# A change to a kernel

A Trainium2 kernel in raw Bass. Each change is traced through the code before it is run; then its result is given, and at the end why.

## The inputs

From the reference program:

~~~python
kernel_name = 'mk_cond_resid_d2_seqx_r4_254f24'
~~~

The reference program's inputs, by name, type and shape:

~~~text
x: float32 [32, 256, 256]
cond_1024: float32 [32, 256]
L0_cond_weight_matrix: float32 [512, 256]
L0_cond_W_proj: float32 [256, 256]
L0_cond_b_proj: float32 [256]
L1_cond_Wq1: float32 [256, 256]
L1_cond_bq1: float32 [256]
L1_cond_Wq2: float32 [256, 256]
L1_cond_bq2: float32 [256]
L1_cond_Wk1: float32 [256, 256]
L1_cond_bk1: float32 [256]
L1_cond_Wk2: float32 [256, 256]
L1_cond_bk2: float32 [256]
L1_cond_Wv: float32 [512, 256]
L1_cond_bv: float32 [256]
L1_cond_alpha: float32 []
~~~

## The kernel

This version passes the check below. Lines that stand in the diff are not repeated here, as marked.

~~~python
from contextlib import ExitStack
import concourse.bass as bass
from concourse import mybir
ALU = mybir.AluOpType
ACT = mybir.ActivationFunctionType
AX = mybir.AxisListType
# ... lines 7 to 13 stand in the diff
    SCALE = float(D) ** -0.5
    assert DT == 2 and ST == 2 and B % 2 == 0 and B >= 6
    BROW = {n: i for i, n in enumerate(("bp", "bq1", "bk1", "bq2", "bk2", "bv"))}
    x_rows = x.rearrange("b (p t) d -> b p (t d)", t=ST)
    out_rows = out.rearrange("b (p t) d -> b p (t d)", t=ST)
    with ExitStack() as ctx:
        def sb(name, shape, dt=F32):
            return ctx.enter_context(nc.sbuf_tensor(name, shape, dt))
        def ps(name, shape):
            return ctx.enter_context(nc.psum_tensor(name, shape, F32))
        def sem(name):
            return ctx.enter_context(nc.semaphore(name))
        we_in = sb("we_in", [P, DT, D])
        wu_in = sb("wu_in", [P, DT, D])
        wp_in = sb("wp_in", [P, DT, D])
        wq1_in = sb("wq1_in", [P, DT, D])
        wk1_in = sb("wk1_in", [P, DT, D])
# ... lines 31 to 38 stand in the diff
        ones = sb("ones", [P, P])
        wT = sb("wT", [P, DT, D])
        w_nat = sb("w_nat", [P, DT, D])
        g1T = sb("g1T", [P, DT, D])
        g2T = sb("g2T", [P, DT, D])
        m_h = sb("m_h", [P, DT, D], F32R)
        m_l = sb("m_l", [P, DT, D], F32R)
        zw_h = sb("zw_h", [P, DT, 2 * D], F32R)
        zw_l = sb("zw_l", [P, DT, 2 * D], F32R)
        condT = sb("condT", [P, DT, B])
        warm = sb("warm", [P, 2])
        biasT = sb("biasT", [P, DT, len(BROW)])
        uT = sb("uT", [P, DT, B])
        rT = sb("rT", [P, DT, B])
        aT = sb("aT", [P, DT, B])
        kappaT = sb("kappaT", [P, DT, B])
        a_kappa = sb("a_kappa", [P, DT, B])
        gT = sb("gT", [P, B, DT])
        q1T = sb("q1T", [P, DT, B])
        q1_k1 = sb("q1_k1", [P, DT, B])
        cT = sb("cT", [P, DT, B])
        rowT = sb("rowT", [P, DT, B])
        w_row = sb("w_row", [B, D])
        row = sb("row", [B, D])
        rows_flat = sb("rows_flat", [33, B, D])
        row_all = sb("row_all", [P, B, D])
        w_all = sb("w_all", [P, B, D])
        a_kappa_col = sb("a_kappa_col", [P, B])
        a1_neg = sb("a1_neg", [P, B])
        a1_diff = sb("a1_diff", [P, B])
        a1_exp = sb("a1_exp", [P, B])
        a1_sum = sb("a1_sum", [P, B])
        a1_rec = sb("a1_rec", [P, B])
        alpha_p1 = sb("alpha_p1", [P, B])
# ... lines 73 to 78 stand in the diff
        t_l = sb("t_l", [P, DT, S], F32R)
        v_h = sb("v_h", [P, ST, D], F32R)
        v_l = sb("v_l", [P, ST, D], F32R)
        x_w = sb("x_w", [P, ST, D])
        shift = sb("shift", [P, 2, ST])
        neg_max = sb("neg_max", [P, ST])
        neg_top = sb("neg_top", [P, ST])
        exp_bias = sb("exp_bias", [P, ST])
        e_nat = sb("e_nat", [P, ST, S])
        den = sb("den", [P, ST])
        r_den = sb("r_den", [P, ST])
        a_nat = sb("a_nat", [P, ST, S])
# ... lines 91 to 125 stand in the diff
        m_ps = t_ps
        def pieces(bank):
            flat = bank[:].rearrange("p t n -> p (t n)")
# ... lines 129 to 137 stand in the diff
            return slice(i, i + 1) if isinstance(i, int) else bass.ds(i, 1)
        def bias_of(name, t):
            return biasT[:, t, BROW[name]:BROW[name] + 1]
        block = ctx.enter_context(nc.Block())
        WARM_UP = 16
        RUNS = [(0, 4), (4, 18), (18, B)]
        @block.sync
# ... lines 145 to 164 stand in the diff
            sp.wait_ge(prep_sb["w_row"], 1)
            sp.dma_start(rows_flat[32:33], w_row[:]).then_inc(w_moved, 16)
            load(2, 0)
            sp.wait_ge(prep_sb["row"], 1)
            sp.dma_start(rows_flat[0:1], row[:]).then_inc(row_moved, 16)
            load(3, 1)
            load(4, 0)
            store(0, 0)
            with sp.Fori(2, B - 4, 2) as i:
                for n in range(2):
                    load(i + (n + 3), (n + 1) % 2)
                    store(i + (n - 1), (n + 1) % 2)
            for i in range(B - 4, B):
                if i + 3 < B:
                    load(i + 3, (i + 1) % 2)
                store(i - 1, (i + 1) % 2)
            for s in range(ST):
                sp.wait_ge(o_done, B + s)
                sp.dma_start(out_rows[B - 1][:, s * D:(s + 1) * D], o_sb[:, 1, s, :]).then_inc(o_stored[1], 16)
            sp.wait_ge(o_stored[0], 16 * (B // 2))
            sp.wait_ge(o_stored[1], 16 * (B // 2 + ST - 1))
        @block.gpsimd
        def _(pool):
            nc.gpsimd.memset(ident[:], 0.0).then_inc(eye_zero, 1)
            pool.wait_ge(eye_zero, 1)
            nc.gpsimd.affine_select(out=ident[:], in_=ident[:], compare_op=ALU.not_equal, fill=1.0,
                                    base=0, pattern=[[-1, P]], channel_multiplier=1).then_inc(eye_made, 1)
            nc.gpsimd.memset(eye[:], 0.0).then_inc(eye_zero, 1)
            pool.wait_ge(eye_zero, 2)
# ... lines 194 to 205 stand in the diff
            def weight_product(dst, lhs, rhs):
                for t in range(DT):
                    for c in range(DT):
                        last = mm(dst[:, t, :], lhs[:, c, t * P:(t + 1) * P], rhs[:, c, :], start=(c == 0), stop=(c == DT - 1))
                return last
            def vector_product(dst, terms):
                for t in range(DT):
                    steps = [(w[:, c, t * P:(t + 1) * P], vT[:, c, :]) for w, vT in terms for c in range(DT)]
                    for n, (w, vT) in enumerate(steps):
                        last = mm(dst[:, t, :], w, vT, start=(n == 0), stop=(n == len(steps) - 1))
                return last
            def feature_sum(dst, products):
# ... lines 218 to 245 stand in the diff
            pe.wait_ge(ld["wq2"], 16)
            weight_product(g1_ps, wq2_in, wT).then_inc(prep_pe["g1"], 1)
            pe.wait_ge(prep_sb["u"], 1)
            pe.wait_ge(ld["wu"], 16)
# ... lines 250 to 257 stand in the diff
            pe.wait_ge(prep_sb["g1"], 1)
            pe.wait_ge(prep_sb["g2"], 1)
            weight_product(m_ps, g1T, g2T).then_inc(prep_pe["m"], 1)
            pe.wait_ge(prep_sb["a_kappa"], 1)
            for c in range(DT):
                last = mm(w_ps, kappaT[:, c, :], g1T[:, c, :], start=(c == 0), stop=(c == DT - 1))
            last.then_inc(prep_pe["w_row"], 1)
            vector_product(g_ps, [(g2T, aT)])
            pe.wait_ge(prep_sb["products"], 1)
            feature_sum(a_kappa_ps, a_kappa).then_inc(prep_pe["g"], 1)
            def split_product(dst, l_h, l_l, r_h, r_l, first=True):
                steps = [(l, r, c) for c in range(2) for l, r in ((l_h, r_h), (l_h, r_l), (l_l, r_h))]
                for n, (l, r, c) in enumerate(steps):
                    last = mm(dst, l(c), r(c), start=(first and n == 0), stop=(n == len(steps) - 1), skip_group_check=True)
                return last
            def queries(slot):
                for e in range(DT):
                    c0 = slice(e * P, (e + 1) * P)
                    last = split_product(t_ps[:, e, :], lambda c: m_h[:, c, c0], lambda c: m_l[:, c, c0],
                                         lambda c: x_h[:, slot, c, :], lambda c: x_l[:, slot, c, :])
                last.then_inc(t_done, 1)
            def scores(slot):
                for s in range(ST):
                    c0 = slice(s * P, (s + 1) * P)
                    last = split_product(s_ps[:, s, :], lambda c: t_h[:, c, c0], lambda c: t_l[:, c, c0],
                                         lambda c: x_h[:, slot, c, :], lambda c: x_l[:, slot, c, :])
                last.then_inc(s_done, 1)
            def values(slot, s):
                c0 = slice(s * P, (s + 1) * P)
                return split_product(vo_ps[:, slot, s, :], lambda c: x_h[:, slot, c, c0], lambda c: x_l[:, slot, c, c0],
                                     lambda c: zw_h[:, c, :], lambda c: zw_l[:, c, :])
            def mix(slot):
                for s in range(ST):
                    c0 = slice(s * P, (s + 1) * P)
                    last = split_product(vo_ps[:, slot, s, D:2 * D], lambda c: a_h[:, c, c0], lambda c: a_l[:, c, c0],
                                         lambda c: v_h[:, c, :], lambda c: v_l[:, c, :], first=False)
                last.then_inc(av_done, 1)
            def a_transpose():
                for k in range(ST):
                    for s in range(ST):
                        last = nc.tensor.transpose(at_ps[:, k, s * P:(s + 1) * P], a_nat[:, s, k * P:(k + 1) * P], ident[:])
                last.then_inc(at_done, 1)
            def step(i, slot, but=()):
                other = 1 - slot
                pe.wait_ge(tl_done, i + 1)
                scores(slot)
                if "o" not in but:
# ... lines 305 to 311 stand in the diff
                mix(other)
# ... lines 313 to 327 stand in the diff
            pe.wait_ge(tl_done, 1)
            scores(0)
            pe.wait_ge(prep_sb["w_row"], 1)
            pe.wait_ge(ld["wq1"], 16)
            vector_product(q1_ps, [(wq1_in, condT)])
            pe.wait_ge(ld["wk1"], 16)
            vector_product(k1_ps, [(wk1_in, condT)])
            vector_product(c_ps, [(wv_in[:, 0], condT), (wv_in[:, 1], rT)]).then_inc(prep_pe["heads"], 1)
            for n in ("zh", "zl", "wh", "wl"):
                pe.wait_ge(prep_sb[n], 1)
# ... lines 338 to 344 stand in the diff
            for c in range(DT):
                last = nc.tensor.transpose(row_ps[:, c * P:(c + 1) * P], rowT[:, c, :], ident[:])
            last.then_inc(prep_pe["row"], 1)
# ... lines 348 to 360 stand in the diff
            values(1, 0)
            values(1, 1).then_inc(v_done, 1)
            pe.wait_ge(vl_done, B - 1)
            pe.wait_ge(al_done, B - 1)
            mix(0)
            pe.wait_ge(a_done, B)
            for k in range(ST):
                for s in range(ST):
                    last = nc.tensor.transpose(tail_ps[k][:, s * P:(s + 1) * P], a_nat[:, s, k * P:(k + 1) * P], ident[:])
                last.then_inc(at_done, 1)
            pe.wait_ge(vl_done, B)
            for k in range(ST):
                pe.wait_ge(al_done, B + k)
                for s in range(ST):
                    c0 = slice(s * P, (s + 1) * P)
                    for n, (a, v) in enumerate(((a_h, v_last_h), (a_h, v_last_l), (a_l, v_last_h))):
                        last = mm(vo_ps[:, 1, s, D:2 * D], a[:, k, c0], v[:, k, :], start=False,
                                  stop=(k == ST - 1 and n == 2), skip_group_check=True)
                    if k == ST - 1:
                        last.then_inc(av_done, 1)
# ... lines 381 to 396 stand in the diff
            activation(warm[:, 1:2], ident[:, 0:1], ACT.Exp)
            act.wait_ge(prep_sb["wnat"], 1)
# ... lines 399 to 406 stand in the diff
                    last = activation(t_h[:, e, :], t_ps[:, e, :], ACT.Identity, bias=gT[:, i, e:e + 1])
                last.then_inc(th_done, 1)
            def exponent(i):
                act.wait_ge(bias_done, i + 1)
                for s in range(ST):
                    last = activation(e_nat[:, s, :], s_ps[:, s, :], ACT.Exp, bias=exp_bias[:, s:s + 1],
                                      accum_out=den[:, s:s + 1])
                last.then_inc(e_done, 1)
            def normalise(i):
                act.wait_ge(rden_done, i + 1)
                for s in range(ST):
# ... lines 418 to 433 stand in the diff
            act.wait_ge(prep_sb["sums"], 1)
            activation(a1_exp[:], a1_diff[:], ACT.Exp).then_inc(prep_sb["a1_exp"], 1)
            act.wait_ge(prep_sb["p1_columns"], 1)
            normalise(0)
            t_high(1)
# ... lines 439 to 447 stand in the diff
                normalise(i)
                if "x" not in but:
                    t_high(i + 1)
            step(1, 1)
            with act.Fori(2, B - 2, 2) as i:
                step(i, 0)
                step(i + 1, 1)
            step(B - 2, 0)
            step(B - 1, 1, ("x",))
            act.wait_ge(v_done, B)
            copy(v_last_h, vo_ps[:, 1, :, 0:D]).then_inc(vh_done, 1)
            for k in range(ST):
                act.wait_ge(at_done, B + k)
                copy(a_h[:, k, :], tail_ps[k]).then_inc(ah_done, 1)
        @block.vector
        def _(dve):
# ... lines 464 to 472 stand in the diff
                    last = stt(out=t_l[:, e, :], in0=t_ps[:, e, :], scalar=gT[:, i, e:e + 1],
                               in1=t_h[:, e, :].bitcast(F32), op0=ALU.add, op1=ALU.subtract)
                last.then_inc(tl_done, 1)
            def a_low(i):
                dve.wait_ge(ah_done, i + 1)
                low(a_l[:], at_ps[:], a_h[:]).then_inc(al_done, 1)
            def v_low(i, slot):
                dve.wait_ge(vh_done, i + 1)
                low(v_l[:], vo_ps[:, slot, :, 0:D], v_h[:]).then_inc(vl_done, 1)
            def shifts(i, slot):
                dve.wait_ge(x_loaded[slot], (i - slot) * 8 + 16)
                for s in range(ST):
                    last = stt(out=x_w[:, s, :], in0=x_nat[:, slot, s, :], scalar=1.0, in1=w_all[:, one(i), :].rearrange("p o n -> p (o n)"),
                               op0=ALU.mult, op1=ALU.mult, accum_out=shift[:, slot, s:s + 1])
                last.then_inc(shift_done, 1)
            def maximum(i):
                dve.wait_ge(s_done, i + 1)
                nc.vector.tensor_reduce(neg_max[:], s_ps[:], AX.X, ALU.max, negate=True).then_inc(max_done, 1)
            def exponent_bias(i, slot):
                dve.wait_ge(shift_done, i + 1)
                dve.wait_ge(max_done, i + 1)
                stt(out=neg_top[:], in0=neg_max[:], scalar=a_kappa_col[:, one(i)], in1=shift[:, slot, :],
                    op0=ALU.subtract, op1=ALU.subtract).then_inc(top_done, 1)
                dve.wait_ge(top_done, i + 1)
                stt(out=exp_bias[:], in0=neg_top[:], scalar=a_kappa_col[:, one(i)], in1=shift[:, slot, :],
                    op0=ALU.add, op1=ALU.add).then_inc(bias_done, 1)
            def denominator(i):
                dve.wait_ge(e_done, i + 1)
                nc.vector.reciprocal(r_den[:], den[:]).then_inc(rden_done, 1)
            def output(j, slot, wait=True):
                dve.wait_ge(av_done, j + 1)
                if wait:
                    dve.wait_ge(o_stored[slot], (j - slot) * 8)
# ... lines 506 to 513 stand in the diff
            dve.wait_ge(prep_pe["rT"], 1)
            nc.vector.tensor_copy(rT[:], rT_ps).then_inc(prep_sb["rT"], 1)
# ... lines 516 to 527 stand in the diff
            low(m_l[:], m_ps[:], m_h[:]).then_inc(prep_sb["ml"], 1)
            dve.wait_ge(prep_pe["g"], 1)
# ... lines 530 to 536 stand in the diff
            shifts(0, 0)
            maximum(0)
            dve.wait_ge(prep_sb["g"], 1)
            exponent_bias(0, 0)
            dve.wait_ge(prep_pe["heads"], 1)
            for t in range(DT):
                last = ts(q1T[:, t, :], q1_ps[:, t, :], bias_of("bq1", t), None, ALU.add)
            last.then_inc(prep_sb["q1"], 1)
            for t in range(DT):
                ts(cT[:, t, :], c_ps[:, t, :], bias_of("bv", t), None, ALU.add)
            dve.wait_ge(prep_sb["q1"], 1)
            for t in range(DT):
                last = stt(out=q1_k1[:, t, :], in0=k1_ps[:, t, :], scalar=bias_of("bk1", t), in1=q1T[:, t, :],
                           op0=ALU.add, op1=ALU.mult)
            last.then_inc(prep_sb["heads"], 1)
            denominator(0)
            dve.wait_ge(prep_pe["sums"], 1)
            ts(a1_neg[:], a1_ps, -SCALE, None, ALU.mult).then_inc(prep_sb["a1_neg"], 1)
            dve.wait_ge(prep_sb["a1_neg"], 1)
            stt(out=a1_diff[:], in0=a1_ps, scalar=SCALE, in1=a1_neg[:], op0=ALU.mult, op1=ALU.add)\
                .then_inc(prep_sb["sums"], 1)
            dve.wait_ge(prep_sb["a1_exp"], 1)
            ts(a1_sum[:], a1_exp[:], float(S), None, ALU.mult).then_inc(prep_sb["a1_sum"], 1)
            dve.wait_ge(prep_sb["a1_sum"], 1)
            nc.vector.reciprocal(a1_rec[:], a1_sum[:]).then_inc(prep_sb["a1_rec"], 1)
            dve.wait_ge(prep_sb["a1_rec"], 1)
            dve.wait_ge(ld["alpha"], 16)
            stt(out=alpha_p1[:], in0=a1_exp[:], scalar=alpha_in[:], in1=a1_rec[:], op0=ALU.mult, op1=ALU.mult)\
                .then_inc(prep_sb["alpha_p1"], 1)
            dve.wait_ge(prep_sb["alpha_p1"], 1)
            ts(neg_alpha_p1[:], alpha_p1[:], -1.0, None, ALU.mult)
            ts(a_row_sum[:], alpha_p1[:], -float(S), 1.0, ALU.mult, ALU.add).then_inc(prep_sb["p1_columns"], 1)
            dve.wait_ge(prep_sb["p1_columns"], 1)
            for t in range(DT):
                last = tt(cT[:, t, :], cT[:, t, :], a_row_sum[:], ALU.mult)
            last.then_inc(prep_sb["c_scaled"], 1)
            dve.wait_ge(prep_sb["c_scaled"], 1)
            tt(rowT[:], cT[:], rT[:], ALU.add).then_inc(prep_sb["rowT"], 1)
            dve.wait_ge(prep_pe["row"], 1)
            nc.vector.tensor_copy(row[:], row_ps).then_inc(prep_sb["row"], 1)
            t_low(1)
# ... lines 578 to 585 stand in the diff
                denominator(i)
                if "x" not in but:
                    shifts(i + 1, 1 - slot)
                if "row" in but:
                    dve.wait_ge(row_spread, 1)
                output(i - 1, 1 - slot, "first" not in but)
                if "x" not in but:
                    t_low(i + 1)
            step(1, 1, ("first", "row"))
            step(2, 0, ("first",))
            dve.wait_ge(w_spread, len(RUNS))
            step(3, 1)
            dve.wait_ge(row_spread, len(RUNS))
            with dve.Fori(4, B - 2, 2) as i:
                step(i, 0)
                step(i + 1, 1)
            step(B - 2, 0)
            step(B - 1, 1, ("x",))
            dve.wait_ge(vh_done, B)
            low(v_last_l, vo_ps[:, 1, :, 0:D], v_last_h).then_inc(vl_done, 1)
            for k in range(ST):
                dve.wait_ge(ah_done, B + k)
                low(a_l[:, k, :], tail_ps[k], a_h[:, k, :]).then_inc(al_done, 1)
            dve.wait_ge(o_stored[1], (B - 2) * 8)
# ... lines 610 to 618 stand in the diff
    from concourse import mybir as _mybir
    from concourse.bass_utils import run_bass_kernel_spmd as _run
# ... lines 621 to 627 stand in the diff
        args.append(nc.dram_tensor(f"in_{name}", a.shape, _mybir.dt.from_np(a.dtype), kind="ExternalInput").ap())
    out = nc.dram_tensor("out_0", arrays["in_x"].shape, _mybir.dt.float32, kind="ExternalOutput").ap()
    build(nc, *args, out)
    r = _run(nc, [arrays], core_ids=[0])
    return r.results[0]["out_0"]
~~~

## The check

Each version is built for the chip and then run in the instruction-level simulator with its race detector on. The run must end, and the outputs must be finite and agree with the reference within bounds. A version can fail by a data race, a semaphore race, a deadlock, NaN or inf, wrong values, a read of memory that it has not written, or a refusal by the build. The simulator fills memory that was never written with NaN and refuses most reads of bytes that still belong to an earlier tile.

## Change 1, to the kernel above

~~~diff
--- before.py
+++ after.py
@@ -7,7 +7,7 @@
 F32 = mybir.dt.float32
 F32R = mybir.dt.float32r
 P = 128
-def build(nc, x, cond, Wul, Wp, Wq1, Wq2, Wk1, Wk2, Wv, alpha, biases, out):
+def build(nc, x, Wul, Wp, Wq1, Wq2, Wk1, Wk2, Wv, alpha, x_columns, we_columns, cond_columns, bias_columns, out):
     B, S, D = x.shape
     DT = D // P
     ST = S // P
@@ -31,8 +31,7 @@
         wq2_in = sb("wq2_in", [P, DT, D])
         wk2_in = sb("wk2_in", [P, DT, D])
         wv_in = sb("wv_in", [P, 2, DT, D])
-        cond_in = sb("cond_in", [B, D])
-        bias_in = sb("bias_in", [len(BROW), D])
+        weT_in = sb("weT_in", [P, DT, D])
         alpha_in = sb("alpha_in", [P, 1])
         ident = sb("ident", [P, P])
         eye = sb("eye", [P, DT, D])
@@ -73,6 +72,7 @@
         neg_alpha_p1 = sb("neg_alpha_p1", [P, B])
         a_row_sum = sb("a_row_sum", [P, B])
         x_nat = sb("x_nat", [P, 2, ST, D])
+        x_col = sb("x_col", [P, 2, DT, S])
         x_h = sb("x_h", [P, 2, DT, S], F32R)
         x_l = sb("x_l", [P, 2, DT, S], F32R)
         t_h = sb("t_h", [P, DT, S], F32R)
@@ -91,35 +91,36 @@
         a_h = sb("a_h", [P, ST, S], F32R)
         a_l = sb("a_l", [P, ST, S], F32R)
         o_sb = sb("o_sb", [P, 2, ST, D])
-        xt_ps = ps("xt_ps", [P, DT, S])
         t_ps = ps("t_ps", [P, DT, S])
         s_ps = ps("s_ps", [P, ST, S])
         at_ps = ps("at_ps", [P, ST, S])
+        at_last_ps = ps("at_last_ps", [P, 2 * S])
         vo_ps = ps("vo_ps", [P, 2, ST, 2 * D])
-        tail_ps = (at_ps[:, 0, :], xt_ps[:, 0, :])
+        tail_ps = (at_ps[:, 0, :], at_last_ps[:, 0:S])
         v_last_h, v_last_l = x_h[:, 0], x_l[:, 0]
-        ld = {n: sem("ld_" + n) for n in ("we", "wu", "wp", "wq1", "wk1", "wq2", "wk2", "wv", "cond", "bias", "alpha")}
+        ld = {n: sem("ld_" + n) for n in ("we", "weT", "wu", "wp", "wq1", "wk1", "wq2", "wk2", "wv", "cond", "bias", "alpha")}
         x_loaded = [sem("x_loaded0"), sem("x_loaded1")]
+        xc_loaded = [sem("xc_loaded0"), sem("xc_loaded1")]
         eye_zero = sem("eye_zero")
         eye_made = sem("eye_made")
         ones_made = sem("ones_made")
-        prep_pe = {n: sem("pe_" + n) for n in ("cond", "wT", "u", "rT", "g1", "g2", "a_kappa", "m", "z", "g", "w_row",
+        prep_pe = {n: sem("pe_" + n) for n in ("u", "rT", "g1", "g2", "a_kappa", "m", "z", "g", "w_row",
                                                "heads", "sums", "row")}
-        prep_sb = {n: sem("sb_" + n) for n in ("cond", "wT", "wnat", "u", "rT", "g1", "g2", "a_kappa", "products", "mh", "ml",
+        prep_sb = {n: sem("sb_" + n) for n in ("wT", "wnat", "u", "rT", "g1", "g2", "a_kappa", "products", "mh", "ml",
                                                "zh", "zl", "wh", "wl", "g", "w_row", "q1", "heads", "a1_neg", "sums", "a1_exp",
                                                "a1_sum", "a1_rec", "alpha_p1", "p1_columns", "c_scaled", "rowT", "row")}
         w_moved = sem("w_moved")
         row_moved = sem("row_moved")
         w_spread = sem("w_spread")
         row_spread = sem("row_spread")
-        xt_done, t_done, s_done, v_done, at_done, av_done = (sem(n) for n in ("xt_done", "t_done", "s_done", "v_done", "at_done", "av_done"))
-        xh_done, th_done, e_done, a_done, vh_done, ah_done = (
-            sem(n) for n in ("xh_done", "th_done", "e_done", "a_done", "vh_done", "ah_done"))
-        xl_done, tl_done, shift_done, max_done, top_done, bias_done, rden_done, vl_done, al_done, o_done = (
-            sem(n) for n in ("xl_done", "tl_done", "shift_done", "max_done", "top_done", "bias_done", "rden_done",
+        xh_done, xs_done = sem("xh_done"), sem("xs_done")
+        t_done, s_done, v_done, at_done, av_done = (sem(n) for n in ("t_done", "s_done", "v_done", "at_done", "av_done"))
+        th_done, e_done, a_done, vh_done, ah_done = (
+            sem(n) for n in ("th_done", "e_done", "a_done", "vh_done", "ah_done"))
+        tl_done, shift_done, max_done, top_done, bias_done, rden_done, vl_done, al_done, o_done = (
+            sem(n) for n in ("tl_done", "shift_done", "max_done", "top_done", "bias_done", "rden_done",
                              "vl_done", "al_done", "o_done"))
         o_stored = [sem("o_stored0"), sem("o_stored1")]
-        wT_ps = vo_ps[:, 0, 0, :].rearrange("p (t n) -> p t n", t=DT)
         g1_ps = vo_ps[:, 0, 1, :].rearrange("p (t n) -> p t n", t=DT)
         g2_ps = vo_ps[:, 1, 0, :].rearrange("p (t n) -> p t n", t=DT)
         z_ps = vo_ps[:, 1, 1, :].rearrange("p (t n) -> p t n", t=DT)
@@ -129,9 +130,8 @@
             return [flat[:, n:n + DT * B].rearrange("p (t b) -> p t b", t=DT) for n in range(0, flat.shape[1], DT * B)]
         u_ps, rT_ps, a_ps, kappa_ps, g_ps = pieces(s_ps)[:5]
         a_kappa_ps = pieces(s_ps)[5][:, 0, :]
-        condT_ps, q1_ps, k1_ps, c_ps = pieces(at_ps)[:4]
-        a1_ps = pieces(at_ps)[4][:, 0, :]
-        biasT_ps = pieces(at_ps)[5][:, :, 0:len(BROW)]
+        q1_ps, k1_ps, c_ps = pieces(at_ps)[:3]
+        a1_ps = pieces(at_ps)[3][:, 0, :]
         w_ps = at_ps[0:B, 0, :]
         row_ps = at_ps[0:B, 0, :]
         def one(i):
@@ -145,20 +145,26 @@
         def _(sp):
             def weight(dst, src, name):
                 sp.dma_start(dst, src.rearrange("(t p) n -> p t n", p=P)).then_inc(ld[name], 16)
-            weight(we_in[:], Wul[D:2 * D, :], "we")
-            weight(wp_in[:], Wp, "wp")
+            def load_x(j, slot):
+                sp.dma_start(x_nat[:, slot].rearrange("p t d -> p (t d)"), x_rows[j]).then_inc(x_loaded[slot], 16)
+            def load_xc(j, slot):
+                sp.dma_start(x_col[:, slot], x_columns[j]).then_inc(xc_loaded[slot], 16)
+            sp.dma_start(weT_in[:], we_columns).then_inc(ld["weT"], 16)
             weight(wq2_in[:], Wq2, "wq2")
             weight(wk2_in[:], Wk2, "wk2")
-            weight(wu_in[:], Wul[0:D, :], "wu")
-            for b in range(2):
-                sp.dma_start(x_nat[:, b].rearrange("p t d -> p (t d)"), x_rows[b]).then_inc(x_loaded[b], 16)
+            load_xc(0, 0)
+            weight(we_in[:], Wul[D:2 * D, :], "we")
             sp.dma_start(wv_in[:].rearrange("p h t n -> p (h t) n"), Wv.rearrange("(a p) n -> p a n", p=P)).then_inc(ld["wv"], 16)
+            load_x(0, 0)
+            load_xc(1, 1)
+            load_x(1, 1)
             weight(wq1_in[:], Wq1, "wq1")
             weight(wk1_in[:], Wk1, "wk1")
             def load(j, slot):
-                sp.wait_ge(xt_done, j - 1)
+                sp.wait_ge(xs_done, j - 1)
+                load_xc(j, slot)
                 sp.wait_ge(shift_done, j - 1)
-                sp.dma_start(x_nat[:, slot].rearrange("p t d -> p (t d)"), x_rows[j]).then_inc(x_loaded[slot], 16)
+                load_x(j, slot)
             def store(j, slot):
                 sp.wait_ge(o_done, j + 1)
                 sp.dma_start(out_rows[j], o_sb[:, slot].rearrange("p t d -> p (t d)")).then_inc(o_stored[slot], 16)
@@ -194,12 +200,32 @@
             nc.gpsimd.affine_select(out=eye[:], in_=eye[:], compare_op=ALU.not_equal, fill=1.0,
                                     base=0, pattern=[[P, DT], [-1, D]], channel_multiplier=1).then_inc(eye_made, 1)
             nc.gpsimd.memset(ones[:], 1.0).then_inc(ones_made, 1)
+            def split(j, slot, wait=True):
+                pool.wait_ge(xc_loaded[slot], (j - slot) * 8 + 16)
+                if wait:
+                    pool.wait_ge(v_done, j - 1)
+                nc.gpsimd.tensor_copy(x_h[:, slot], x_col[:, slot]).then_inc(xh_done, 1)
+                pool.wait_ge(xh_done, j + 1)
+                nc.gpsimd.tensor_tensor(x_l[:, slot], x_col[:, slot], x_h[:, slot].bitcast(F32), ALU.subtract).then_inc(xs_done, 1)
+            def spread(partition, dst, run, done):
+                b0, b1 = RUNS[run]
+                nc.gpsimd.partition_broadcast(dst[:, b0:b1, :], rows_flat[partition:partition + 1, b0:b1, :]).then_inc(done, 1)
+            split(0, 0, False)
+            split(1, 1, False)
             pool.wait_ge(w_moved, 16)
-            for b0, b1 in RUNS:
-                nc.gpsimd.partition_broadcast(w_all[:, b0:b1, :], rows_flat[32:33, b0:b1, :]).then_inc(w_spread, 1)
+            for run in range(len(RUNS)):
+                spread(32, w_all, run, w_spread)
+            split(2, 0)
             pool.wait_ge(row_moved, 16)
-            for b0, b1 in RUNS:
-                nc.gpsimd.partition_broadcast(row_all[:, b0:b1, :], rows_flat[0:1, b0:b1, :]).then_inc(row_spread, 1)
+            spread(0, row_all, 0, row_spread)
+            split(3, 1)
+            spread(0, row_all, 1, row_spread)
+            split(4, 0)
+            spread(0, row_all, 2, row_spread)
+            split(5, 1)
+            with pool.Fori(6, B, 2) as j:
+                split(j, 0)
+                split(j + 1, 1)
         @block.tensor
         def _(pe):
             mm = nc.tensor.matmul
@@ -218,28 +244,10 @@
                 for c in range(DT):
                     last = mm(dst, ones[:], products[:, c, :], start=(c == 0), stop=(c == DT - 1))
                 return last
-            def x_transpose(j, slot):
-                for d in range(DT):
-                    for s in range(ST):
-                        last = nc.tensor.transpose(xt_ps[:, d, s * P:(s + 1) * P], x_nat[:, slot, s, d * P:(d + 1) * P], ident[:])
-                last.then_inc(xt_done, 1)
             pe.wait_ge(eye_made, 1)
             for n in range(WARM_UP):
                 nc.tensor.transpose(vo_ps[:, 1, 1, 0:P], ident[:], ident[:])
             pe.wait_ge(ld["cond"], 16)
-            for c in range(DT):
-                nc.tensor.transpose(condT_ps[:, c, :], cond_in[:, c * P:(c + 1) * P], ident[0:B, 0:B])
-            pe.wait_ge(ld["bias"], 16)
-            for c in range(DT):
-                last = nc.tensor.transpose(biasT_ps[:, c, :], bias_in[:, c * P:(c + 1) * P], ident[0:len(BROW), 0:len(BROW)])
-            last.then_inc(prep_pe["cond"], 1)
-            pe.wait_ge(ld["we"], 16)
-            for c in range(DT):
-                for e in range(DT):
-                    last = nc.tensor.transpose(wT_ps[:, c, e * P:(e + 1) * P], we_in[:, e, c * P:(c + 1) * P], ident[:])
-            last.then_inc(prep_pe["wT"], 1)
-            pe.wait_ge(ones_made, 1)
-            pe.wait_ge(prep_sb["cond"], 1)
             pe.wait_ge(ld["wp"], 16)
             vector_product(u_ps, [(wp_in, condT)]).then_inc(prep_pe["u"], 1)
             pe.wait_ge(prep_sb["wT"], 1)
@@ -250,8 +258,6 @@
             vector_product(rT_ps, [(wu_in, uT)]).then_inc(prep_pe["rT"], 1)
             pe.wait_ge(ld["wk2"], 16)
             weight_product(g2_ps, wk2_in, wT).then_inc(prep_pe["g2"], 1)
-            pe.wait_ge(x_loaded[0], 16)
-            x_transpose(0, 0)
             pe.wait_ge(prep_sb["rT"], 1)
             vector_product(a_ps, [(wq2_in, rT)])
             vector_product(kappa_ps, [(wk2_in, rT)]).then_inc(prep_pe["a_kappa"], 1)
@@ -305,7 +311,7 @@
                     pe.wait_ge(o_done, i - 1)
                 values(slot, 0)
                 if "t" not in but:
-                    pe.wait_ge(xl_done, i + 2)
+                    pe.wait_ge(xs_done, i + 2)
                     queries(other)
                 pe.wait_ge(vl_done, i)
                 pe.wait_ge(al_done, i)
@@ -313,15 +319,10 @@
                 values(slot, 1).then_inc(v_done, 1)
                 pe.wait_ge(a_done, i + 1)
                 a_transpose()
-                if "xt" not in but:
-                    pe.wait_ge(x_loaded[slot], (i - slot) * 8 + 32)
-                    x_transpose(i + 2, slot)
             pe.wait_ge(prep_sb["mh"], 1)
             pe.wait_ge(prep_sb["ml"], 1)
-            pe.wait_ge(xl_done, 1)
+            pe.wait_ge(xs_done, 1)
             queries(0)
-            pe.wait_ge(x_loaded[1], 16)
-            x_transpose(1, 1)
             pe.wait_ge(ld["wv"], 16)
             weight_product(z_ps, wT, wv_in[:, 1]).then_inc(prep_pe["z"], 1)
             pe.wait_ge(prep_sb["g"], 1)
@@ -338,7 +339,7 @@
             values(0, 0)
             pe.wait_ge(prep_sb["heads"], 1)
             feature_sum(a1_ps, q1_k1).then_inc(prep_pe["sums"], 1)
-            pe.wait_ge(xl_done, 2)
+            pe.wait_ge(xs_done, 2)
             queries(1)
             values(0, 1).then_inc(v_done, 1)
             pe.wait_ge(prep_sb["rowT"], 1)
@@ -348,13 +349,11 @@
             pe.wait_ge(prep_sb["row"], 1)
             pe.wait_ge(a_done, 1)
             a_transpose()
-            pe.wait_ge(x_loaded[0], 32)
-            x_transpose(2, 0)
             step(1, 1, ("o",))
             with pe.Fori(2, B - 2, 2) as i:
                 step(i, 0)
                 step(i + 1, 1)
-            step(B - 2, 0, ("xt",))
+            step(B - 2, 0)
             pe.wait_ge(tl_done, B)
             scores(1)
             pe.wait_ge(o_done, B - 2)
@@ -381,16 +380,15 @@
         @block.scalar
         def _(act):
             copy, activation = nc.scalar.copy, nc.scalar.activation
-            act.dma_start(cond_in[:], cond).then_inc(ld["cond"], 16)
-            act.dma_start(bias_in[:], biases).then_inc(ld["bias"], 16)
+            act.dma_start(condT[:], cond_columns).then_inc(ld["cond"], 16)
+            act.dma_start(biasT[:], bias_columns).then_inc(ld["bias"], 16)
+            act.dma_start(wp_in[:], Wp.rearrange("(t p) n -> p t n", p=P)).then_inc(ld["wp"], 16)
+            act.dma_start(wu_in[:], Wul[0:D, :].rearrange("(t p) n -> p t n", p=P)).then_inc(ld["wu"], 16)
             act.dma_start(alpha_in[:], alpha.rearrange("(a n) -> a n", a=1).to_broadcast([P, 1])).then_inc(ld["alpha"], 16)
             act.wait_ge(eye_made, 1)
             activation(warm[:, 0:1], ident[:, 0:1], ACT.Gelu)
-            act.wait_ge(prep_pe["cond"], 1)
-            copy(biasT[:], biasT_ps)
-            copy(condT[:], condT_ps).then_inc(prep_sb["cond"], 1)
             act.wait_ge(prep_pe["u"], 1)
-            act.wait_ge(prep_sb["cond"], 1)
+            act.wait_ge(ld["bias"], 16)
             for t in range(DT):
                 last = activation(uT[:, t, :], u_ps[:, t, :], ACT.Gelu, bias=bias_of("bp", t))
             last.then_inc(prep_sb["u"], 1)
@@ -399,8 +397,6 @@
             copy(zw_h[:, :, D:2 * D], w_nat[:]).then_inc(prep_sb["wh"], 1)
             act.wait_ge(prep_pe["g2"], 1)
             copy(g2T[:], g2_ps).then_inc(prep_sb["g2"], 1)
-            def x_high(slot):
-                copy(x_h[:, slot], xt_ps[:]).then_inc(xh_done, 1)
             def t_high(i):
                 act.wait_ge(t_done, i + 1)
                 for e in range(DT):
@@ -418,16 +414,12 @@
                     last = activation(a_nat[:, s, :], e_nat[:, s, :], ACT.Identity, bias=neg_alpha_p1[:, one(i)],
                                       scale=r_den[:, s:s + 1])
                 last.then_inc(a_done, 1)
-            act.wait_ge(xt_done, 1)
-            x_high(0)
             act.wait_ge(prep_pe["m"], 1)
             copy(m_h[:], m_ps[:]).then_inc(prep_sb["mh"], 1)
             act.wait_ge(prep_pe["w_row"], 1)
             copy(w_row[:], w_ps).then_inc(prep_sb["w_row"], 1)
             act.wait_ge(prep_sb["g"], 1)
             t_high(0)
-            act.wait_ge(xt_done, 2)
-            x_high(1)
             act.wait_ge(prep_pe["z"], 1)
             copy(zw_h[:, :, 0:D], z_ps).then_inc(prep_sb["zh"], 1)
             exponent(0)
@@ -439,9 +431,6 @@
             def step(i, slot, but=()):
                 act.wait_ge(at_done, i)
                 copy(a_h[:], at_ps[:]).then_inc(ah_done, 1)
-                if "x" not in but:
-                    act.wait_ge(xt_done, i + 2)
-                    x_high(1 - slot)
                 act.wait_ge(v_done, i)
                 copy(v_h[:], vo_ps[:, 1 - slot, :, 0:D]).then_inc(vh_done, 1)
                 exponent(i)
@@ -464,9 +453,6 @@
             tt, ts, stt = nc.vector.tensor_tensor, nc.vector.tensor_scalar, nc.vector.scalar_tensor_tensor
             def low(dst, src, high):
                 return tt(dst, src, high.bitcast(F32), ALU.subtract)
-            def x_low(i, slot):
-                dve.wait_ge(xh_done, i + 1)
-                low(x_l[:, slot], xt_ps[:], x_h[:, slot]).then_inc(xl_done, 1)
             def t_low(i):
                 dve.wait_ge(th_done, i + 1)
                 for e in range(DT):
@@ -506,8 +492,9 @@
                 tt(o_sb[:, slot], vo_ps[:, slot, :, D:2 * D], row_all[:, one(j), :].to_broadcast([P, ST, D]),
                    ALU.add).then_inc(o_done, 1)
             dve.wait_ge(eye_made, 2)
-            dve.wait_ge(prep_pe["wT"], 1)
-            tt(wT[:], wT_ps, eye[:], ALU.add).then_inc(prep_sb["wT"], 1)
+            dve.wait_ge(ld["weT"], 16)
+            tt(wT[:], weT_in[:], eye[:], ALU.add).then_inc(prep_sb["wT"], 1)
+            dve.wait_ge(ld["we"], 16)
             tt(w_nat[:], we_in[:], eye[:], ALU.add).then_inc(prep_sb["wnat"], 1)
             dve.wait_ge(prep_pe["g1"], 1)
             ts(g1T[:], g1_ps, SCALE, None, ALU.mult).then_inc(prep_sb["g1"], 1)
@@ -516,12 +503,11 @@
             dve.wait_ge(prep_sb["wh"], 1)
             low(zw_l[:, :, D:2 * D], w_nat[:], zw_h[:, :, D:2 * D]).then_inc(prep_sb["wl"], 1)
             dve.wait_ge(prep_pe["a_kappa"], 1)
-            dve.wait_ge(prep_sb["cond"], 1)
+            dve.wait_ge(ld["bias"], 16)
             for t in range(DT):
                 ts(aT[:, t, :], a_ps[:, t, :], bias_of("bq2", t), SCALE, ALU.add, ALU.mult)
                 last = ts(kappaT[:, t, :], kappa_ps[:, t, :], bias_of("bk2", t), None, ALU.add)
             last.then_inc(prep_sb["a_kappa"], 1)
-            x_low(0, 0)
             dve.wait_ge(prep_sb["a_kappa"], 1)
             tt(a_kappa[:], aT[:], kappaT[:], ALU.mult).then_inc(prep_sb["products"], 1)
             dve.wait_ge(prep_sb["mh"], 1)
@@ -530,7 +516,6 @@
             nc.vector.tensor_copy(a_kappa_col[:], a_kappa_ps)
             nc.vector.tensor_copy(gT[:].rearrange("p b t -> p t b"), g_ps).then_inc(prep_sb["g"], 1)
             t_low(0)
-            x_low(1, 1)
             dve.wait_ge(prep_sb["zh"], 1)
             low(zw_l[:, :, 0:D], z_ps, zw_h[:, :, 0:D]).then_inc(prep_sb["zl"], 1)
             dve.wait_ge(w_spread, 1)
@@ -578,8 +563,6 @@
             shifts(1, 1)
             def step(i, slot, but=()):
                 a_low(i - 1)
-                if "x" not in but:
-                    x_low(i + 1, 1 - slot)
                 maximum(i)
                 exponent_bias(i, slot)
                 v_low(i - 1, 1 - slot)
@@ -610,9 +593,11 @@
             for s in range(ST):
                 dve.wait_ge(av_done, B + s)
                 tt(o_sb[:, 1, s, :], vo_ps[:, 1, s, D:2 * D], row_all[:, B - 1, :], ALU.add).then_inc(o_done, 1)
-_INS = ["x", "cond_1024", "L0_cond_weight_matrix", "L0_cond_W_proj", "L1_cond_Wq1", "L1_cond_Wq2", "L1_cond_Wk1",
-        "L1_cond_Wk2", "L1_cond_Wv", "L1_cond_alpha"]
+_INS = ["x", "L0_cond_weight_matrix", "L0_cond_W_proj", "L1_cond_Wq1", "L1_cond_Wq2", "L1_cond_Wk1", "L1_cond_Wk2",
+        "L1_cond_Wv", "L1_cond_alpha"]
 _BIASES = ["L0_cond_b_proj", "L1_cond_bq1", "L1_cond_bk1", "L1_cond_bq2", "L1_cond_bk2", "L1_cond_bv"]
+def _columns(a):
+    return a.T.reshape(a.shape[1] // P, P, a.shape[0]).transpose(1, 0, 2)
 def kernel(**inputs):
     import numpy as _np
     import concourse.bacc as _bacc
@@ -621,7 +606,12 @@
     nc = _bacc.Bacc("TRN2", target_bir_lowering=False, num_devices=1)
     arrays, args = {}, []
     laid_out = {name: inputs[name] for name in _INS}
-    laid_out["biases"] = _np.stack([_np.asarray(inputs[name]) for name in _BIASES])
+    x = _np.asarray(inputs["x"])
+    b, s, d = x.shape
+    laid_out["x_columns"] = x.reshape(b, P, s // P, d // P, P).transpose(0, 4, 3, 2, 1).reshape(b, P, d // P, s)
+    laid_out["we_columns"] = _columns(_np.asarray(inputs["L0_cond_weight_matrix"])[d:])
+    laid_out["cond_columns"] = _columns(_np.asarray(inputs["cond_1024"]))
+    laid_out["bias_columns"] = _columns(_np.stack([_np.asarray(inputs[name]) for name in _BIASES]))
     for name, a in laid_out.items():
         a = _np.ascontiguousarray(a)
         arrays[f"in_{name}"] = a
~~~

### Trace

1. The diff in order.
- `build` arguments: host-laid `x_columns`, `we_columns`, `cond_columns`, `bias_columns` replace `cond`, `biases`.
- SBUF: `cond_in`, `bias_in` go; `weT_in` and `x_col` come.
- PSUM: `xt_ps` goes, `at_last_ps` `[P, 2*S]` comes; `tail_ps[1]` moves to it; `wT_ps`, `condT_ps`, `biasT_ps` go; the `at_ps` pieces are renumbered.
- Semaphores: `ld["weT"]`, `xc_loaded`, `xs_done` come; `xt_done`, `xl_done`, the `cond` entries and `prep_pe["wT"]` go.
- sync: load order changes; `load` gates `load_xc` on `xs_done` and `load_x` on `shift_done`.
- gpsimd: `split` (copy and subtract), `spread`, a `Fori(6, B, 2)`.
- tensor: all cond, bias, weight and x transposes go, with their waits.
- scalar: four more or changed DMAs, `x_high` and two copies go.
- vector: `x_low` goes, `wT` is summed from `weT_in`, bias waits use `ld["bias"]`.
- host: `_columns` and the x layout.

2. Space and legality. S = D = 256 with DT = ST = 2. `x_col` is 2·2·256·4 = 4096 bytes per partition and `weT_in` 2048; two tiles of 1024 leave. PSUM swaps one 2 KiB bank for one 2 KiB bank. The new Pool operations use `x_col`, `x_h`, `x_l`, all SBUF, so the rule that GpSimd cannot touch PSUM is kept.

3. Host layout. Row s of x sits at p·2+t. `x_columns` reshapes to (b, p, t, c, q) and transposes to (b, q, c, t, p), so column t·128+p holds token p·2+t. That equals what the former transposes wrote at `s * P:(s + 1) * P`. `_columns` gives (128, DT, rows), which matches `condT`, `biasT` and `weT_in`: `weT_in[q, c, e]` is We[e, c·128+q], as the old transpose produced. The values agree.

4. New readers of loaded data. `condT` is read by PE after `pe.wait_ge(ld["cond"], 16)`. `biasT` is read by ACT and DVE after `ld["bias"]`. `wT` waits on `ld["weT"]`, `w_nat` on `ld["we"]`. `wp` and `wu` moved to the ACT queue and keep their semaphores and PE waits. All written before read.

5. `split` by hand. Could `x_h[:, slot]` be overwritten while PE reads it? For j=2, `pool.wait_ge(v_done, 1)`: `values(0, 1)` is the last reader of x 0, after `queries(0)` and `scores(0)`. For j=7 it waits for 6, so x 5's values are done. `pool.wait_ge(xh_done, j + 1)` separates the two Pool operations. The load side: `load(2,0)` waits `xs_done` 1, so `split(0)` has finished with `x_col` slot 0; `load(7,1)` waits 6, so `split(5)` is done. `xc_loaded[0]` is 16 for j=0, 32 for j=2, 48 for j=4, matching (j−slot)·8+16. `x_nat` has only `shifts` as reader now, covered by `shift_done`.

6. Deadlock through Pool order? The row DMA stands behind `load(2, 0)`, which needs `xs_done` 1 and `shift_done` 1. From Pool `shifts(0)` itself needs only `w_spread` 1, and the w spreads come before `split(2)`. `split(2)` needs `v_done` 1, which PE reaches before its wait on `prep_sb["row"]`. `split(3)` needs `v_done` 2: PE step 1 carries "o", so no output is awaited. `split(4)` needs `v_done` 3: PE step 2 needs `o_done` 1, from `output(0)`, which waits `row_spread` 1, already issued before `split(3)`. DVE asks for all three runs only after step 3, where outputs 0 to 2 lie inside run (0, 4). `split(5)` follows the last spread. No cycle.

7. PSUM reuse. The tail at k=1 writes the fresh `at_last_ps`; k=0 writes `at_ps` after `al_done` B−1. `queries` overwrites `t_ps` after `tl_done` i+1. `scores(slot)` at step i follows the previous step's `a_done` i. `v_last_h` writes `x_h[:, 0]` after `v_done` B, when x B−2 is finished with. These keep their waits.

8. Waits that left with the removed PE block: `ld["cond"]` (kept above), `ld["bias"]` (PE no longer reads bias), `ld["we"]` (moved), `prep_sb["cond"]` (replaced), and `pe.wait_ge(ones_made, 1)`. Who else guards `ones`? PE reads it in `feature_sum`: `mm(dst, ones[:], products[:, c, :], ...)`. No added line waits on `ones_made`; every omitted region is supplied by a hunk, and none contains another such wait.

9. Is `ones` ordered transitively before the first `feature_sum(a_kappa_ps, a_kappa)`? Its writer is `nc.gpsimd.memset(ones[:], 1.0).then_inc(ones_made, 1)`, issued after the `eye` affine_select. PE's Pool wait is `eye_made` 1, from the earlier `ident` select. `products` comes from DVE, whose only Pool wait by then is `eye_made` 2, raised by the `eye` select, again before the memset. ACT waits `eye_made` 1. SP's early loads wait on nothing from Pool.

10. Could `xs_done` carry it? `split(0)` follows the memset on Pool, and PE waits `xs_done` 1, but that line stands before `queries(0)`, after the first `feature_sum`. DVE's `w_spread` wait likewise comes after `prep_pe["g"]`, which that `feature_sum` itself raises. So no path of semaphores joins the memset to the first matmul on `ones`. The Trainium skill's overview says engines run in parallel and synchronise only through semaphores. The memset will probably finish long before, so the numbers may be right, but the order is unproved.

11. Forecast. The ring buffers, Pool order, layouts and PSUM reuse close. What remains is the write of `ones` by Pool against its read by PE in the first `feature_sum`, with `ones_made` incremented and never awaited. That is missing order on every schedule, so the race detector should report a data race there. The doubt is only whether the detector judges by order or by observed time.

Verdict before the run: it fails with a data race (chance of passing: 6 in 100).

### Result

The version failed with a data race.

~~~text
RaceCondition: Single-core race (core 0)
READ(ones) without proper synchronization with prior op WRITE(ones) which is Pool instruction #10, but this READ is only synchronized with Pool instructions through #9.
Prior Instruction I-156 :  PL Memset out=[dt.float32@ones_set:[[128, 128], [1, 128]]] mode=Const constant=1065353216  update:S[ones_made]++1
Current Instruction I-285 :  PE Matmult wait:S[sb_products]>=1 out=[dt.float32@s_ps_set+320:[[512, 128], [1, 32]]] in=[dt.float32@a_kappa_set:[[64, 128], [1, 32]], dt.float32@ones_set:[[128, 128], [1, 128]]] start_tensor_calc=True stop_tensor_calc=False tile_size=(128, 128) tile_position=(0, 0) 
~~~

## Trying a fix

Steps 8 to 10 found this fault. The message's WRITE(ones) is Pool instruction #10, the `ones` memset that raises `ones_made`; the READ is PE's first `feature_sum` matmul, waiting on `sb_products` and ordered only through Pool #9. The repair restores PE's deleted wait on `ones_made`.

~~~diff
--- before.py
+++ after.py
@@ -270,4 +270,5 @@
             last.then_inc(prep_pe["w_row"], 1)
             vector_product(g_ps, [(g2T, aT)])
+            pe.wait_ge(ones_made, 1)
             pe.wait_ge(prep_sb["products"], 1)
             feature_sum(a_kappa_ps, a_kappa).then_inc(prep_pe["g"], 1)
~~~

The wait puts the memset before both uses of `ones`, since the later `feature_sum(a1_ps, q1_k1)` follows on the same engine. It adds no cycle: the memset precedes every `split` and needs nothing from PE. The count of 1 is the only increment of `ones_made`. What remains is a second race hidden by the first, perhaps in the new Pool splits or the reused `at_ps` pieces, whose waits the trace found closed. Chance of passing: 85 in 100.

The patched version failed with a data race.

~~~text
RaceCondition: Serialization hazard (Pool instruction with Q7 core 2 reading SBUF partitions 32-47 then Pool instruction with Q7 core 0 reading SBUF partitions 32-47): the earlier instruction is Pool instruction #14 and engine Pool is only synchronized with Pool instructions through #13 when the current instruction issues; two Q7 cores both reading, or both writing, the same 16 SBUF partitions at the same time can corrupt data and hang the Pool engine (seen on trn2 hardware). Make the Pool engine wait for the earlier instruction's completion before it issues the current one.
Earlier instruction:
I-164 :  PL TensorTensor wait:S[xh_done]>=2 out=[dt.float32r@x_l_set+512:[[1024, 128], [1, 512]]] in=[dt.float32@x_col_set+512:[[1024, 128], [1, 512]], dt.float32@x_h_set+512:[[1024, 128], [1, 512]]] op=AluOpType.subtract  update:S[xs_done]++1
Current instruction:
[cut]
~~~

### A second try, on top of the first

The first fault is gone: `ones` is no longer named, and a second fault that it hid now shows. Earlier instruction I-164 is Pool #14, the subtract of `split(1, 1, False)`, where core 2 reads partitions 32-47. The current instruction is cut from the message. By code order it is the first `spread(32, w_all, run, w_spread)`, whose source starts at partition 32, so core 0 reads there. `w_moved` does not order Pool after #14, since PE reaches `w_row` after `xs_done` 1 alone. Change 1 set this off by putting splits before the broadcasts. Pool must await `xs_done` 2. The same slip stands in reverse before `split(2, 0)`: `v_done` 1 proves only the first `w_spread`, so Pool must await all three. The row broadcasts start at partition 0, where core 0 reads its own partitions in both kinds.

~~~diff
--- before.py
+++ after.py
@@ -214,6 +214,8 @@
             split(1, 1, False)
             pool.wait_ge(w_moved, 16)
+            pool.wait_ge(xs_done, 2)
             for run in range(len(RUNS)):
                 spread(32, w_all, run, w_spread)
+            pool.wait_ge(w_spread, len(RUNS))
             split(2, 0)
             pool.wait_ge(row_moved, 16)
~~~

Both boundaries between the partition-32 broadcasts and the full-width splits now carry a completion wait. `xs_done` 2 comes from earlier Pool work that needs only loads, and `w_spread` 3 from the three broadcasts just issued, so no cycle arises. Later increments of both semaphores follow the waits or do not exist. The remaining risk is a further fault that these two hid, such as a Pool hazard between a split and a row broadcast. Chance of passing: 84 in 100.

The patched version passed the check.

The run confirms that the patched version passes the check; it was not run on a chip. The patch cures both faults. It gives up the overlap of the first broadcast with `split(1)` and of `split(2)` with the last broadcasts. No run tested the `w_spread` wait alone. The second try says that "PE reaches `w_row` after `xs_done` 1 alone"; PE raises `prep_pe["w_row"]` before its first `xs_done` wait, so `w_moved` carries no `xs_done` order.

## Why change 1 failed

The deciding rule for `ones` comes from the first message: a read needs proper synchronization with its write, here a chain of waits. The Trainium skill's architecture overview agrees that engines run in parallel unless a semaphore joins them. Before the change `pe.wait_ge(ones_made, 1)` gave that chain.

The rule for Pool comes from the second message: two Q7 cores that access the same 16 partitions in the same way need the first instruction's completion between them, and the cores are counted from the operand's start partition. Program order on Pool is not enough. Before the change no full-width copy or subtract stood around the partition-32 broadcasts.

On a chip only timing would protect the read of `ones`; the memset would probably finish long before, since the read stands behind weight loads and products, but that was not run. The Pool hazard is real on trn2, where it can corrupt data or hang the engine.

The trace in hindsight. The forecast of a data race was right, and steps 8 to 10 decided it. The first result settles the doubt of step 11: the detector objects to missing order without any wrong value being reported.

The trace named no second fault, and the runs showed one. Step 11 is false where it says that the Pool order closes and that only `ones` remains. Step 6 examined Pool's order for deadlock alone, and step 5 separated the two operations inside one `split`; neither asked which cores read partitions 32-47 when a split and a partition-32 broadcast follow each other. Step 1 is loose where it says that the transposes go with their waits, since `pe.wait_ge(ld["cond"], 16)` stays, as step 8 notes. The patched version closes both boundaries.

To carry over. When a block of engine work is deleted, list every wait inside it and find which later read on that engine still relied on each one; a semaphore left with an increment and no wait marks the tile to trace. When work is added to Pool, take each pair of Pool instructions that can be in flight together, adjacent or not, and count the cores from the start partition of each operand. Where two different cores would both read, or both write, the same 16 partitions, or one would read what the other wrote, find the completion wait between them. Different start partitions alone are no fault: a partition-32 broadcast and a partition-0 broadcast both read their source through core 0.
